# A change to a kernel

A Trainium2 kernel in Tile. Each change is traced through the code before it is run; then its result is given, and at the end why.

## The inputs

From the reference program:

~~~python
kernel_name = 'mk_gnn_preln_d1_gnn_r8_49c34e'
_drawn_inputs = setup_inputs
def setup_inputs(seed: int=0):
    np.random.seed(seed)
    _w = jnp.asarray
    def _rec_inputs():
        import jax
        import jax.numpy as jnp
        _gk = jax.random.key(seed)
        x = -0.000202 + 1 * jax.random.normal(jax.random.fold_in(_gk, 1), (12500, 128), jnp.float32)
        _s = jax.random.randint(jax.random.fold_in(_gk, 2), (200000,), 0, 12500, jnp.int32)
        _d = jax.random.randint(jax.random.fold_in(_gk, 3), (200000,), 0, 12500, jnp.int32)
        _loop = jnp.arange(12500, dtype=jnp.int32)
        src = jnp.concatenate([_s, _d, _loop])
        dst = jnp.concatenate([_d, _s, _loop])
        _o = jnp.argsort(dst, stable=True)
        src = src[_o]
        dst = dst[_o]
        edge_attr_64 = 0.000155561 + 1.00019 * jax.random.normal(jax.random.fold_in(_gk, 11), (412500, 64), jnp.float32)
        return (x, src, dst, edge_attr_64)
    x, src, dst, edge_attr_64 = _rec_inputs()
    def _L0_gnn_setup():
        import jax, jax.numpy as jnp
        import numpy as np
        N_NODES, N_EDGES = (6250, 75000)
        NODE_DIM, EDGE_DIM = (128, 64)
        H, HD = (4, 32)
        key = jax.random.key(seed)
        k = jax.random.split(key, 6)
        node_features = jax.random.normal(k[0], (N_NODES, NODE_DIM), jnp.float32)
        edge_indices = jax.random.randint(k[1], (2, N_EDGES), 0, N_NODES, jnp.int32)
        edge_features = jax.random.normal(k[2], (N_EDGES, EDGE_DIM), jnp.float32)
        W_node = jax.random.normal(k[3], (H * HD, NODE_DIM), jnp.float32) / np.sqrt(NODE_DIM).astype(np.float32)
        W_edge = jax.random.normal(k[4], (H * HD, EDGE_DIM), jnp.float32) / np.sqrt(EDGE_DIM).astype(np.float32)
        a = jax.random.normal(k[5], (H, 3 * HD), jnp.float32)
        return {'node_features': node_features, 'edge_indices': edge_indices, 'edge_features': edge_features, 'W_node': W_node, 'W_edge': W_edge, 'a': a}
    _L0_gnn_all = _L0_gnn_setup()
    _L0_gnn_in = {k: v for k, v in _L0_gnn_all.items() if k in ('W_node', 'W_edge', 'a')}
    del _L0_gnn_all
    return {'x': x, 'src': src, 'dst': dst, 'edge_attr_64': edge_attr_64, 'L0_gnn_W_node': _L0_gnn_in['W_node'], 'L0_gnn_W_edge': _L0_gnn_in['W_edge'], 'L0_gnn_a': _L0_gnn_in['a']}
def setup_inputs(seed=0):
    import zlib
    import numpy as np
    out = dict(_drawn_inputs(seed))
    spreads = {}
    factors = {}
    for name, (base, spread) in spreads.items():
        noise = np.random.default_rng([zlib.crc32(name.encode()), seed]).standard_normal(out[name].shape)
        drawn = base * np.exp(spread * noise) if base else spread * noise
        out[name] = jnp.asarray(drawn.astype(out[name].dtype))
    for name, factor in factors.items():
        out[name] = (out[name] * factor).astype(out[name].dtype)
    return out
~~~

## The kernel

This version passes the check below. Parts that the changes do not touch are left out, as marked.

~~~python
from contextlib import ExitStack
import concourse.bass as bass
import concourse.tile as tile
from concourse import mybir
from concourse.bass import ds
from concourse.masks import make_identity
from concourse._compat import with_exitstack
F32 = mybir.dt.float32
BF16 = mybir.dt.bfloat16
I32 = mybir.dt.int32
U8 = mybir.dt.uint8
AF = mybir.ActivationFunctionType
OP = mybir.AluOpType
AX = mybir.AxisListType
ENG = mybir.EngineType
P = 128
N = 12500
D = 128
E = 412500
K = 64
H = 4
HD = D // H
T = 7
CE = T * P
CT = 2 * T
NCH = -(-E // CE)
LAST = -(-(E - (NCH - 1) * CE) // P)
SB = 4
CB = 2 * SB - 1
NBT = -(-NCH // CB)
ALONE = 4
NSC = -(-(NCH + CB) // 2)
NC2 = NSC * 2
HALF = 4 * P
MB = 2
MC = MB * CB
W = 32
G = 4
RING = 3
AHEAD = 4
EARLY = 5
NB = -(-N // P)
NQ = NB * (P // W)
GB = 7
XB = 9
LOOSE = 4
RAW = (T * CB, 2 * XB)
XS = 3
R = 2 * SB * H
NQT = P // R
AW = HD + 3
HB = HD + 1
EROW = H * AW
ROW = EROW + H
SPLIT = 2 * AW
RUN = (G - 1) * ROW + SPLIT
BUF = max(CE, MC * 2 * AW, CB * H * AW)
BANKS = 2
BIG = 2.0**100
ROWSEMS = 8
WIDE = ROW * 4
NODE = H * 4
LEVELS = 5
RINGS = 8192
RL = 32
SPROWS = 96
ACTROWS = 64
EVERY = 4
EPS = 1e-5
def tiles_of(c):
    return 0 if c >= NCH else T if c < NCH - 1 else LAST
def rows_of(c, t):
    return min(P, E - c * CE - t * P)
def chunk_of(b):
    return min(b * CB, NCH)
def by_row(b):
    return (2 if b % EVERY == 0 else 1) if LOOSE < b < NBT - 1 else 0
def merges():
    pairs = [(b, b + MB - 1) for b in range(0, NBT - ALONE, MB)]
    return pairs + [(b, b) for b in range(len(pairs) * MB, NBT)]
def merge_of(b):
    return next((i, j) for i, j in merges() if i <= b <= j)
def chunks_of(first, last):
    return chunk_of(last + 1) - chunk_of(first)
def parts():
    got, b0 = [], 0
    for n in [GB] * (NB // GB - 1) + [GB // 2, GB - GB // 2]:
        last = (b0 + n) * P + 2 * W
        b = next((b for _, b in merges() if chunk_of(b + 1) * CE * N >= last * E), NBT - 1)
        got.append((b0, n, b if b0 + n < NB else NBT - 1))
        b0 += n
    return got
def groups_of(n):
    if n <= 4:
        return [(0, n, 0)]
    return [(0, 4, 0), (n - 4, 4, n - 4)]
# ... lines 97 to 109 left out
):
    nc = tc.nc
    NG = -(-NC2 // P)
    const = ctx.enter_context(tc.tile_pool(name="const", bufs=1))
    dram = ctx.enter_context(tc.tile_pool(name="dram", bufs=1, space=bass.MemoryType.DRAM))
    padded = dram.tile([NB * P + 1, ROW], F32, name="table")
    table = padded[:NB * P, :]
    table_b = padded.bitcast(U8).rearrange("n c -> (n c)")
    near = dram.tile([NB * P, H], F32, name="near")
    near_b = near.bitcast(U8).rearrange("n c -> (n c)")
    pens = dram.tile([NC2, CE + 1], F32, name="pens")
    ident = const.tile([P, P], F32, name="ident")
    make_identity(nc, ident)
    rsame = const.tile([P, W], F32, name="rsame")
    tsel = const.tile([P, P // W], F32, name="tsel")
    riota = const.tile([P, W], F32, name="riota")
    nc.gpsimd.iota(riota, pattern=[[1, W]], base=0, channel_multiplier=0,
                   allow_small_or_imprecise_dtypes=True)
    eps = const.tile([P, 1], F32, name="eps")
    nc.gpsimd.memset(eps, EPS)
    rcol = const.tile([P, 1], F32, name="rcol")
    pid_c = const.tile([P, 1], I32, name="pid_c")
    nc.gpsimd.iota(pid_c, pattern=[[0, 1]], base=0, channel_multiplier=1)
    floor = const.tile([P, NC2], F32, name="floor")
    acc = const.tile([P, NQ, AW], F32, name="acc")
    spared = [0]
    def spare(n):
        spared[0] += n
        return acc.rearrange("p q d -> p (q d)")[:, spared[0] - n:spared[0]]
    lastm = const.tile([P, NC2, 2], F32, name="lastm")
    new = const.tile([P, NC2], F32, name="new")
    shared = const.tile([P, NC2], I32, name="shared")
    q0 = shared[0:1, :]
    row_at = shared[P // 2:P // 2 + NBT - 3, :2 * P]
    least_b = const.tile([1, NC2], I32, name="least_b")
    wa3 = const.tile([P, SB, R], F32, name="wa3")
    ext = const.tile([P, NG, 2], F32, name="ext")
    base = const.tile([1, NC2], F32, name="base")
    bad = const.tile([1, NC2], F32, name="bad")
    left_row = bad[:, :NSC]
    logits = const.tile([P, T, R], F32, name="logits")
    nc.gpsimd.memset(logits, 0.0)
    pen_sb = const.tile([R, CE + 1], F32, name="pen_sb")
    nc.gpsimd.memset(pen_sb, 0.0)
    total = const.tile([1, 1], I32, name="total")
    lw = const.tile([P, CB, W * H], F32, name="lw")
    power = const.tile([P, LEVELS], I32, name="power")
    for k in range(LEVELS):
        nc.vector.memset(power[:, k:k + 1], W >> (k + 1))
    gate = const.tile([P, 1], F32, name="gate")
    carry_m = const.tile([P, 1], F32, name="carry_m")
    nc.gpsimd.memset(carry_m, 0.0)
    carry = const.tile([P, AW - 1], F32, name="carry")
    nc.gpsimd.memset(carry, 0.0)
    near_sems = [tc.alloc_semaphore(f"near{k}") for k in range(2)]
    near_done = [0, 0]
    late_sems, late_done = [tc.alloc_semaphore("late")], [0]
    row_sems = [tc.alloc_semaphore(f"rows{k}") for k in range(ROWSEMS)]
    row_done = [0] * ROWSEMS
    lone_sems = [tc.alloc_semaphore(f"lone{k}") for k in range(ROWSEMS)]
    lone_done = [0] * ROWSEMS
    indices = ctx.enter_context(tc.tile_pool(name="indices", bufs=AHEAD))
    opening = ctx.enter_context(tc.tile_pool(name="ring0", bufs=1))
    second = ctx.enter_context(tc.tile_pool(name="ring1", bufs=1))
    def index(b):
        t = indices.tile([P, CB, 2, T], I32, name="ends")
        nc.sync.dma_start(t.rearrange("p q w t -> p (q w t)"), ends[:, chunk_of(b) * 2 * T:(chunk_of(b) + CB) * 2 * T])
        return t
    with (
        tc.manual_schedule(),
        tc.tile_pool(name="prep3", bufs=2) as p3,
        tc.tile_pool(name="prep1", bufs=1) as p1,
        tc.tile_pool(name="prep2", bufs=2) as p2,
        tc.tile_pool(name="prep_ps1", bufs=1, space=bass.MemoryType.PSUM) as pp1,
        tc.tile_pool(name="prep_ps", bufs=2, space=bass.MemoryType.PSUM) as pps,
    ):
        early = [index(b) for b in range(2)]
        raw = [opening.tile([P, T * CB, ROW], F32, name="hs"), second.tile([P, T * CB, ROW], F32, name="hs")]
# ... lines 188 to 193 left out
        wn = p1.tile([P, D], F32, name="wn")
        nc.scalar.dma_start(wn, w_node)
        we = p1.tile([P, 2, K], F32, name="we")
        for s in range(2):
            nc.scalar.dma_start(we[:, s, :], w_edge)
        ac = p1.tile([P, 3], F32, name="ac")
        nc.scalar.dma_start(ac, a_col)
        first = p1.tile([P, 1], F32, name="first")
        nc.scalar.activation(first, eps, AF.Sqrt)
        pid = p1.tile([P, 1], I32, name="pid")
        nc.vector.tensor_copy(pid, pid_c)
        pr = p1.tile([P, 2], I32, name="pr")
        nc.vector.tensor_scalar(pr[:, 0:1], pid, W - 1, None, op0=OP.bitwise_and)
        nc.vector.tensor_scalar(pr[:, 1:2], pid, 5, None, op0=OP.arith_shift_right)
        prf = p1.tile([P, 2], F32, name="prf")
# ... lines 209 to 216 left out
        tn = p1.tile([P, NB, H], F32, name="tn")
        loaded = []
        def load_extents():
            for g in range(NG):
                n = min(P, NC2 - g * P)
                dch = p3.tile([P, XB, D], F32, name="xg", bufs=5).rearrange("p b d -> p (b d)")[:, :CE].bitcast(I32)
                nc.sync.dma_start(dch[:n, :], dstc[g * P:g * P + n, :])
                loaded.append(dch)
        def lines():
            t = p3.tile([P, XB, D], F32, name="xg", bufs=5).rearrange("p b d -> p (b d)")
            return t[:, :NC2], t[:, NC2:2 * NC2]
        def extent(g):
            n = min(P, NC2 - g * P)
            dch = loaded[g]
            pen = p3.tile([P, XB, ROW], F32, name="rows").rearrange("p b d -> p (b d)")[:, :CE + 1]
            rise = p3.tile([P, XB, D], F32, name="xg", bufs=5).rearrange("p b d -> p (b d)")[:, :CE - 1].bitcast(I32)
            nc.vector.memset(pen[:, ::CE], -BIG)
            nc.vector.tensor_tensor(rise[:n, :], dch[:n, 1:], dch[:n, :CE - 1], op=OP.subtract)
            nc.vector.tensor_scalar(pen[:n, 1:CE], rise[:n, :], 0.0, -BIG, op0=OP.not_equal, op1=OP.mult)
            nc.sync.dma_start(pens[g * P:g * P + n, :], pen[:n, :])
            nc.vector.tensor_reduce(ext[:n, g, 0:1], dch[:n, :], AX.X, OP.min)
            nc.vector.tensor_reduce(ext[:n, g, 1:2], rise[:n, :], AX.X, OP.min)
# ... lines 239 to 242 left out
        def load_rows(b0, n):
# ... lines 244 to 248 left out
            else:
                full = min(n, (N - b0 * P) // P)
                s.x = p3.tile([P, XB, D], F32, name="xg", bufs=5)
# ... lines 252 to 257 left out
            s.stats = p2.tile([P, XB, 2, 3], F32, name="stats", bufs=5)
# ... lines 259 to 264 left out
        def measure(u):
            s = u.s
            for i in range(u.i0, u.i0 + u.m):
                nc.vector.bn_stats(s.stats[:, i, :, :].rearrange("p a b -> p (a b)"), s.x[:, i, :])
            if u is not s.units[-1]:
                return
            n = s.n
            tot = p2.tile([P, XB, 2], F32, name="tot", bufs=5)
            nc.vector.tensor_tensor(tot[:, :n, :], s.stats[:, :n, 0, 1:], s.stats[:, :n, 1, 1:], op=OP.add)
            dif = p2.tile([P, XB], F32, name="dif", bufs=5)
# ... lines 275 to 279 left out
        def root(s):
            n = s.n
            s.rstd = p2.tile([P, XB], F32, name="rstd", bufs=5)
            nc.scalar.activation(s.rstd[:, :n], s.var, AF.Sqrt, bias=eps, scale=1.0 / D)
            rooted.append(s)
        def deviate(s):
            n = s.n
            nc.vector.reciprocal(s.rstd[:, :n], s.rstd[:, :n])
            s.shift = p2.tile([P, XB], F32, name="shift", bufs=5)
            nc.vector.scalar_tensor_tensor(s.shift[:, :n], s.mean2, -0.5, s.rstd[:, :n], op0=OP.mult, op1=OP.mult)
        def normalize(u):
            s = u.s
            u.hn = p2.tile([P, XS, D], F32, name="hn", bufs=3)
            for i in range(u.m):
                k = slice(u.i0 + i, u.i0 + i + 1)
                if i == XS - 1 and u.i0 < 2 * XS:
                    nc.vector.tensor_scalar(u.hn[:, i, :], s.x[:, k, :].rearrange("p b d -> p (b d)"),
                                            s.rstd[:, k], s.shift[:, k], op0=OP.mult, op1=OP.add)
                else:
                    nc.scalar.activation(u.hn[:, i, :], s.x[:, k, :].rearrange("p b d -> p (b d)"), AF.Identity,
                                         scale=s.rstd[:, k], bias=s.shift[:, k])
        def turn(u):
            pt = pps.tile([P, XS, P], F32, name="pt")
            for i in range(u.m):
                nc.tensor.transpose(pt[:, i, :], u.hn[:, i, :], ident)
            u.pt = pt
        def keep_turned(u):
            u.hT = p2.tile([P, XS, P], F32, name="hT", bufs=3)
            nc.vector.tensor_scalar(u.hT[:, :u.m, :], u.pt[:, :u.m, :], 0.0, None, op0=OP.max)
        def project(u):
            u.ph = pps.tile([P, XS, ROW], F32, name="ph")
            for i in range(u.m):
                nc.tensor.matmul(u.ph[:, i, :], u.hT[:, i, :], wall, start=True, stop=True)
        def keep_rows(u):
            s = u.s
            if u is s.units[0] and not s.raw:
                s.rows = p3.tile([P, XB, ROW], F32, name="rows")
            rows = s.rows[:, u.i0:u.i0 + u.m, :]
            nc.scalar.copy(rows, u.ph[:, :u.m, :])
            nc.vector.memset(rows[:, :, :EROW].rearrange("p b (h k) -> p b h k", h=H)[:, :, :, HD:HD + 2], 1.0)
            return s if u is s.units[-1] and not s.raw else None
        def write(s):
            nc.scalar.dma_start(table[s.b0 * P:(s.b0 + s.n) * P, :].rearrange("(b p) c -> p b c", p=P),
                                s.rows[:, :s.n, :])
            nc.vector.tensor_copy(tn[:, s.b0:s.b0 + s.n, :], s.rows[:, :s.n, EROW:])
        def keep_near():
            pn = pp1.tile([NB, H, P], F32, name="pn")
            for h in range(H):
                nc.tensor.transpose(pn[:, h, :], tn[:, :, h], ident)
            turned = p1.tile([NB, P, H], F32, name="turned")
            nc.scalar.copy(turned.rearrange("b p h -> b h p"), pn)
            nc.sync.dma_start(near.rearrange("(b p) h -> b (p h)", p=P), turned.rearrange("b p h -> b (p h)"))
# ... lines 332 to 335 left out
        def load_next():
            if len(groups) < len(sizes):
                s = load_rows(starts[len(groups)], sizes[len(groups)])
                groups.append(s)
                units.extend(s.units)
# ... lines 341 to 351 left out
        a_diag = p1.tile([P, 3, H], F32, name="a_diag")
        nc.vector.tensor_tensor(a_diag, ac[:, :, None].to_broadcast([P, 3, H]),
                                tsel[:, None, :].to_broadcast([P, 3, H]), op=OP.mult)
        pw = pp1.tile([P, D], F32, name="pw")
# ... lines 356 to 358 left out
        pa = pp1.tile([P, 2 * H], F32, name="pw")
# ... lines 360 to 362 left out
        def edge_matrix():
            pe = pp1.tile([P, H], F32, name="pw")
            nc.tensor.matmul(pe, we.rearrange("p s k -> p (s k)"), a_diag[:, 2, :], start=True, stop=True)
            for s in range(2):
                for j in range(SB - s):
                    at = (2 * j + s) * H
                    nc.vector.tensor_copy(wa3[s * K:(s + 1) * K, j, at:at + H], pe[s * K:(s + 1) * K, :])
        def chunk_ranges():
# ... lines 371 to 374 left out
            pb = [pp1.tile([P, NC2], F32, name=f"pb{k}") for k in range(2)]
# ... lines 376 to 421 left out
        while k < len(units):
# ... lines 423 to 434 left out
            if k + 2 < len(units):
                turn(units[k + 2])
                u = units[k + 2]
                if u is u.s.units[-1]:
                    load_next()
            full = keep_rows(units[k]) if 0 <= k else None
            for _ in range(1 if k < whole - 4 else 3):
                if done < min(k + ahead + 1, len(units)) and (done < whole or k >= whole - 4):
                    measure(units[done])
                    done += 1
# ... lines 445 to 458 left out
    work = stack.enter_context(tc.tile_pool(name="work", bufs=1))
    rings = [opening, second, stack.enter_context(tc.tile_pool(name="ring2", bufs=1))]
    ps = stack.enter_context(tc.tile_pool(name="ps", bufs=1, space=bass.MemoryType.PSUM))
    bank = ps.tile([P, T * R + W + GB * 4 + MC * 2 + (LEVELS - 1) * T * CB], F32, name="exr")
# ... lines 463 to 467 left out
    z_ps = ps.tile([2 * R, CE], F32, name="z")
    nc.scalar.copy(rows_ps, riota)
    hot = work.tile([P, T, CB, W], F32, name="hot")
    away = work.tile([P, CB * T], I32, name="away")
    odd = work.tile([P, CB * T], I32, name="odd")
    pick = work.tile([P, T, CB, W * H // 2], F32, name="pick")
    class Batch:
        pass
    def load(s):
        c0 = s.c0
        s.eft = work.tile([P, SB, CE], F32, name="eft")
        full = CB // 2
        nc.sync.dma_start(s.eft[:, :full, :], ef[c0 * K:c0 * K + full * P, :].rearrange("(j p) e -> p j e", p=P))
        nc.sync.dma_start(s.eft[:K, full, :], ef[c0 * K + full * P:(c0 + CB) * K, :])
    def load_near(s):
        _, at = nc.values_load_multi_w_load_instructions(
            least_b[0:1, s.c0:s.c0 + s.chunks], engines=[ENG.SP], min_val=0, max_val=(NB * P - W) * NODE,
            skip_runtime_bounds_check_because="a dst is at most N, and N + W at most NB * P")
        for i, v in enumerate(at):
            by_itself(nc.sync.dma_start(
                lw[:, i, :].bitcast(U8),
                near_b[ds(v, W * NODE)].rearrange("(o c) -> o c", o=1).to_broadcast([P, W * NODE])),
                f"near{s.b}", near_sems, near_done, s.b % 2)
    def spread(s):
        landed(nc.scalar, f"near{s.b}", near_sems, near_done, s.b % 2, lw[:, :, :])
        n = W * H // 2
        nc.scalar.copy(pick[:, :, :s.chunks, :], lw[:, None, :s.chunks, :n].to_broadcast([P, T, s.chunks, n]))
    def choose(s):
# ... lines 496 to 501 left out
        for k in range(LEVELS):
            n = W * H >> (k + 1)
            bit = (bits_ps[:, k, :] if k < LEVELS - 1 else odd).rearrange("p (q t) -> p t q", t=T)[:, :, :s.chunks]
            if k:
                more = pick[:, :, :s.chunks, n:2 * n]
            else:
                more = lw[:, None, :s.chunks, n:].to_broadcast([P, T, s.chunks, n])
            nc.vector.copy_predicated(pick[:, :, :s.chunks, :n], bit[:, :, :, None].to_broadcast([P, T, s.chunks, n]), more)
    def open_rows(s):
        s.hs = raw[s.b] if s.b < 2 else rings[s.b % RING].tile([P, T * CB, ROW], F32, name="hs")
        s.left = P * by_row(s.b)
    def clear_rows(s):
        s.tiles = []
        for t in range(T):
            for q in range(s.chunks):
                if t >= tiles_of(s.c0 + q) or rows_of(s.c0 + q, t) < P:
                    nc.vector.memset(s.hs[:, t * CB + q, :], 0.0)
                if t < tiles_of(s.c0 + q) and t * CB + q >= (RAW[s.b] if s.b < 2 else by_row(s.b)):
                    s.tiles.append((t, q))
    def gather(s, behind=None):
        if behind is not None:
            hold = nc.gpsimd.memset(gate, 0.0)
            tc.add_manual_dep(hold.ins, behind.ins.name,
                              mybir.DependencyInfo(mybir.DependencyClass.Sync, mybir.DependencyReason.DATA))
        for t, q in s.tiles:
            n = rows_of(s.c0 + q, t)
            load = nc.gpsimd.indirect_dma_start(
                out=s.hs[:n, t * CB + q, :], out_offset=None, in_=table[:, :],
                in_offset=bass.IndirectOffsetOnAxis(ap=s.ends[:n, q, 0, t:t + 1], axis=0))
            if s.b == NBT - 1 and t >= EARLY:
                by_itself(load, "late", late_sems, late_done, 0)
            else:
                by_itself(load, f"rows{s.b}", row_sems, row_done, s.b % ROWSEMS)
    def by_itself(load, group, sems, done, k):
        load.then_inc(sems[k], 16)
        done[k] += 16
        tc.add_to_no_dep_group(group, load.ins)
        tc.no_tile_sem_insts.add(load.ins.name)
    def row_by_row(s, engine, kind, n):
        last = s.left
        s.left = max(0, last - n)
        some = last - s.left
        while last > s.left:
            first = max(s.left, last - RL, (last - 1) // P * P)
            _, at = nc.values_load_multi_w_load_instructions(
                row_at[s.b - 2:s.b - 1, first:last], engines=[kind], min_val=0, max_val=(NB * P - 1) * WIDE,
                skip_runtime_bounds_check_because="a src is below N, and N at most NB * P")
            for i, v in enumerate(at, first):
                by_itself(engine.dma_start(s.hs[i % P:i % P + 1, i // P, :].bitcast(U8),
                                           table_b[ds(v, WIDE)].rearrange("(o c) -> o c", o=1)),
                          f"lone{s.b}", lone_sems, lone_done, s.b % ROWSEMS)
            last = first
        return n - some
    def landed(engine, group, sems, done, k, *what):
        wait = engine.wait_ge(sems[k], done[k], synchronizes=[engine.lower_ap(w) for w in what])
        tc.declare_no_dep(wait.ins, group=group, reason="the semaphore counts these loads")
        tc.declare_fence(wait.ins, group=group)
    def load_pen(s):
        s.pen = pen_sb
        rows = pens[s.c0:s.c0 + CB, :]
        nc.sync.dma_start(s.pen[:CB * H, :], rows[:, None, :].to_broadcast([CB, H, CE + 1]))
    def own_half(s, product):
        tc.add_to_no_dep_group(f"z{s.b}", product.ins)
        return product
    def on_half(s, step):
        tc.declare_no_dep(step.ins, group=f"z{s.b + 1}", reason="the next batch has the other 32 partitions")
        tc.add_manual_dep(step.ins, s.made.ins.name, mybir.DependencyInfo(mybir.DependencyClass.Sync, mybir.DependencyReason.DATA))
    def begin(s):
        s.z = z_ps[s.b % 2 * R:(s.b % 2 + 1) * R, :]
        for part in (slice(0, HALF), slice(HALF, CE)):
            for j in range(SB):
                n = P if 2 * j + 1 < CB else K
                s.made = own_half(s, nc.tensor.matmul(s.z[:, part], wa3[:n, j, :], s.eft[:n, j, part],
                                                      start=(j == 0), stop=(j == SB - 1)))
    def mark(s):
        s.hot = hot
        if s.b == NBT - 1:
            s.hot = work.tile([P, SB, CE], F32, name="eft").rearrange("p j e -> p (j e)")[
                :, :T * CB * W].rearrange("p (t q r) -> p t q r", q=CB, r=W)
        dk = work.tile([P, CB * T], I32, name="dk")
        dst = s.ends[:, :, 1, :]
        nc.vector.tensor_scalar(dk.rearrange("p (q t) -> p q t", t=T), dst, W - 1, None, op0=OP.bitwise_and)
        key = work.tile([P, CB * T], F32, name="key")
# ... lines 585 to 592 left out
    def weigh(s, before):
        if s.b:
            landed(nc.vector, f"rows{s.b}", row_sems, row_done, s.b % ROWSEMS,
                   s.hs[:, RAW[1] if s.b == 1 else by_row(s.b):EARLY * CB if s.b == NBT - 1 else T * CB, :],
                   *([s.ends[:, :, :, :]] if s.b < NBT - 1 else []))
        if by_row(s.b):
            landed(nc.vector, f"lone{s.b}", lone_sems, lone_done, s.b % ROWSEMS, s.hs[:, :by_row(s.b), :])
        zst = work.tile([P, T, R], F32, name="zst")
        att = work.tile([P, BUF], F32, name="a")[:R, :CE]
        up = ps.tile([P, BANKS * 512], F32, name="up")[:R, :CE]
        own = s.hs[:, :, :EROW].rearrange("p (t q) (h k) -> p t q h k", t=T, h=H)[:, :, :s.chunks, :, AW - 1]
        def grouped(what, g):
            return what.rearrange("r (t g i) -> r g t i", g=NQT, i=R)[:, g, :, :]
        for t0, t1 in ((0, EARLY), (EARLY, T)) if s.b == NBT - 1 else ((0, T),):
            if t0:
                landed(nc.vector, "late", late_sems, late_done, 0, s.hs[:, EARLY * CB:, :], s.ends[:, :, :, :])
            e0, e1 = t0 * P, t1 * P
            nc.vector.tensor_tensor(logits[:, t0:t1, :s.chunks * H].rearrange("p t (q h) -> p t q h", h=H),
                                    own[:, t0:t1], pick[:, t0:t1, :s.chunks, :H], op=OP.add)
            nc.vector.transpose(zst[:, t0:t1, :].rearrange("p t i -> p (t i)"),
                                logits[:, t0:t1, :].rearrange("p t i -> p (t i)"))
            for g in range(NQT):
                on_half(s, nc.vector.tensor_tensor(grouped(att, g)[:, t0:t1, :], grouped(s.z, g)[:, t0:t1, :],
                                                   zst[g * R:(g + 1) * R, t0:t1, :], op=OP.add))
            z = s.z[:, e0:e1]
            on_half(s, nc.vector.scalar_tensor_tensor(z, att[:, e0:e1], 0.2, att[:, e0:e1], op0=OP.mult, op1=OP.max))
            if before:
                collect(before, 0)
            on_half(s, nc.vector.tensor_tensor_scan(up[:, e0:e1], s.pen[:, e0:e1], z, up[:, e0 - 1:e0] if e0 else 0.0,
                                                    op0=OP.add, op1=OP.max))
        m = work.tile([P, BUF], F32, name="m")[:R, :CE]
        nc.vector.tensor_tensor_scan(m[:, ::-1], s.pen[:, CE:0:-1], up[:, ::-1], 0.0, op0=OP.add, op1=OP.max)
        on_half(s, nc.vector.tensor_tensor(att, s.z, m, op=OP.subtract))
        both = work.tile([P, 2, T, R], F32, name="both")
        for g in range(NQT):
            nc.scalar.activation(both[g * R:(g + 1) * R, 0, :, :], grouped(att, g), AF.Exp)
        if before:
            collect(before, 1)
        for g in range(NQT):
            nc.vector.scalar_tensor_tensor(both[g * R:(g + 1) * R, 1, :, :], grouped(s.pen[:, 1:], g), -1.0 / BIG,
                                           grouped(m, g), op0=OP.mult, op1=OP.mult)
        nc.vector.transpose(ex_ps.rearrange("p t r -> p (t r)"), both[:, 0, :, :].rearrange("p t r -> p (t r)"))
        nc.vector.transpose(zst.rearrange("p t r -> p (t r)"), both[:, 1, :, :].rearrange("p t r -> p (t r)"))
        nc.vector.tensor_copy(own, zst[:, :, :s.chunks * H].rearrange("p t (q h) -> p t q h", h=H))
    def scatter(s):
        by_chunk = s.hs[:, :, :EROW].rearrange("p (t q) k -> p q t k", q=CB)
        flat = s.hs.rearrange("p i c -> p (i c)")
        s.sums = []
        if s.chunks < CB:
            scatter_few(s, by_chunk)
            return
        for g in range(2):
            for q in range(G * g, min(G * (g + 1), s.chunks)):
                rows = by_chunk[:, q, :, :].rearrange("p t (h k) -> p t h k", h=H)[:, :, :, :HB]
                nc.vector.tensor_tensor(
                    rows, rows, ex_ps[:, :, q * H:(q + 1) * H, None].to_broadcast([P, T, H, HB]), op=OP.mult)
            q0 = g * (G - 1)
            pa = ps.tile([P, RUN], F32, name="pa", bufs=3)
            s.sums.append(pa)
            for t in range(T):
                at = (t * CB + q0) * ROW + g * SPLIT
                scattered[s.b] = nc.tensor.matmul(pa, s.hot[:, t, q0:q0 + G, :].rearrange("p q r -> p (q r)"), flat[:, at:at + RUN],
                                 start=(t == 0), stop=(t == T - 1))
    def scatter_few(s, by_chunk):
        for q in range(s.chunks):
# ... lines 658 to 660 left out
            if q % G == 0:
                pa = ps.tile([P, RUN], F32, name="pa", bufs=3)
# ... lines 663 to 669 left out
    def collect(s, g):
        pa = s.sums[g]
        step = G - 1 if s.chunks == CB else G
        first, last = merge_of(s.b)
        if s.b == first and g == 0:
            n = chunks_of(first, last)
            if s.b < NBT - 1:
                r = work.tile([P, AW * (MC + 1)], F32, name="r")
            else:
                r = pick.rearrange("p t q n -> p (t q n)")
            merged[first] = r[:, :AW * (n + 1)].rearrange("p (d c) -> p d c", d=AW)
        for q in range(g * step, min(g * step + G, s.chunks)):
            at = 1 + s.c0 - chunk_of(first) + q
            row = (q - g * step) * W
            for h in range(H):
                k = (q - g * (G - 1)) * ROW + h * AW - g * SPLIT
                if s.chunks < CB:
                    k = h * AW
                if k < 0 or k + AW > RUN:
                    continue
                to = merged[first][h * W:(h + 1) * W, :, at]
                nc.scalar.copy(to, pa[row:row + W, k:k + AW])
    def merge(c0, n, r):
        flat = (AW - 1) * (n + 1)
        f = ps.tile([P, BANKS * 512], F32, name="up")[:, :flat].rearrange("p (d c) -> p d c", d=AW - 1)
        nc.vector.memset(f[:, :, 0], 0.0)
        m = r[:, AW - 1, 1:n + 1]
        run = work.tile([P, MC + 1], F32, name="run")
        nc.vector.tensor_copy(run[:, 0:1], carry_m)
        mc = work.tile([P, MC], F32, name="mc")
# ... lines 700 to 703 left out
        dif = work.tile([P, 2, MC], F32, name="dif")
# ... lines 705 to 708 left out
        scale = work.tile([P, MC], F32, name="scale")
# ... lines 710 to 714 left out
        val = work.tile([P, CE], F32, name="up")[:, :flat].rearrange("p (d c) -> p d c", d=AW - 1)
# ... lines 716 to 719 left out
        put = work.tile([P, BUF], F32, name="a")[:, :MC * 2 * AW].rearrange("p (c j d) -> p c j d", c=MC, j=2)
# ... lines 721 to 735 left out
    def load_chunks(g):
        n = min(P, NC2 - g * P)
        dch = work.tile([P, CE], I32, name="up")
        nc.sync.dma_start(dch[:n, :], dstc[g * P:g * P + n, :])
        return dch[:n, :]
    def highest(g, dch):
        n = min(P, NC2 - g * P)
        nc.vector.memset(ext[:, g, 1:2], 0.0)
        nc.vector.tensor_reduce(ext[:n, g, 1:2], dch, AX.X, OP.max)
    def count_windows():
        far = work.tile([P, NG], I32, name="far")
        nc.vector.tensor_tensor(far, ext[:, :, 1], ext[:, :, 0], op=OP.subtract)
        nc.vector.tensor_scalar(far, far, 5, None, op0=OP.arith_shift_right)
        more = work.tile([P, NG], F32, name="more")
        nc.vector.tensor_copy(more, far)
        row = ps.tile([P, RUN], F32, name="pa", bufs=3)[:1, :NC2]
        for g in range(NG):
            n = min(P, NC2 - g * P)
            nc.tensor.matmul(row[:, g * P:g * P + n], more[:n, g:g + 1], ident[:n, :n], start=True, stop=True)
        return row
    def add_windows(row):
        both = work.tile([1, NC2], F32, name="both")
# ... lines 758 to 760 left out
        sum_f = work.tile([1, 1], F32, name="sum_f")
        nc.vector.tensor_reduce(sum_f, left_row, AX.X, OP.add)
        need = work.tile([P, CE], F32, name="up")[0:1, :NC2]
        nc.vector.memset(need, 0.0)
        for b0, n, b in parts():
            c = chunk_of(b + 1)
            if c < NCH:
                nc.vector.memset(need[:, c:c + 1], float((b0 + n) * (P // W)))
        nc.vector.tensor_tensor(both, q0, need, op=OP.is_lt)
        more_f = work.tile([1, 1], F32, name="more_f")
        nc.vector.tensor_reduce(more_f, both, AX.X, OP.add)
        nc.vector.tensor_scalar(more_f, more_f, 1.0, None, op0=OP.min)
        nc.vector.tensor_tensor(total, more_f, sum_f, op=OP.max)
    held_x = {}
    def load_part(pool, b0, n):
        full = min(n, (N - b0 * P) // P)
        xg = pool.tile([P, GB, D], F32, name="xg")
        nc.sync.dma_start(xg[:, :full, :], x[b0 * P:(b0 + full) * P, :].rearrange("(b p) d -> p b d", p=P))
        if full < n:
            nc.vector.memset(xg[:, full, :], 0.0)
            nc.sync.dma_start(xg[:N - (b0 + full) * P, full, :], x[(b0 + full) * P:N, :])
        return xg
    def finish(pool, psum, tag, em, b0, n, by_act=False):
        q = slice(b0 * 4, (b0 + n) * 4)
        full = min(n, (N - b0 * P) // P)
        left = N - (b0 + full) * P
        xg = held_x.pop(b0, None)
        if xg is None:
            xg = load_part(pool, b0, n)
        em = em[:, :n * 4]
        nc.scalar.activation(em, acc[:, q, AW - 1], AF.Exp, scale=-1.0)
        rest = pool.tile([P, GB * 4], F32, name="rest")[:, :n * 4]
# ... lines 793 to 796 left out
        wgt = pool.tile([P, BUF], F32, name="a")[:, :GB * 4 * HD].rearrange("p (q d) -> p q d", d=HD)
# ... lines 798 to 800 left out
        po = psum.tile([P, 2, 512], F32, name=tag)[:, :, :2 * GB * HD].rearrange("p k (h b d) -> p k h b d", h=2, d=HD)
# ... lines 802 to 812 left out
        def store():
            nc.sync.dma_start(out[b0 * P:(b0 + full) * P, :].rearrange("(b p) d -> p b d", p=P), xg[:, :full, :])
            if full < n:
                nc.scalar.dma_start(out[(b0 + full) * P:N, :], xg[:left, full, :])
# ... lines 817 to 832 left out
    def rows_late(s):
# ... lines 834 to 837 left out
        both = ps.tile([P, BANKS * 512], F32, name="up")
        more = ps.tile([P, RUN], F32, name="pa", bufs=3)
        turned = {}
        for u in range(n // XS + 1):
            if u * XS < n:
                hn = spare(XS * D).rearrange("p (i d) -> p i d", d=D)
                for i in range(XS):
                    k = slice(u * XS + i, u * XS + i + 1)
                    if i == XS - 1:
                        nc.vector.tensor_scalar(hn[:, i, :], s.x[:, k, :].rearrange("p b d -> p (b d)"),
                                                s.rstd[:, k], shift[:, k], op0=OP.mult, op1=OP.add)
                    else:
                        nc.scalar.activation(hn[:, i, :], s.x[:, k, :].rearrange("p b d -> p (b d)"), AF.Identity,
                                             scale=s.rstd[:, k], bias=shift[:, k])
                pt = (more if u % 2 else both)[:, :XS * P]
                for i in range(XS):
                    nc.tensor.transpose(pt[:, i * P:(i + 1) * P], hn[:, i, :], ident)
                turned[u] = spare(XS * P)
                nc.vector.tensor_scalar(turned[u], pt, 0.0, None, op0=OP.max)
            if u:
# ... lines 858 to 862 left out
                nc.vector.memset(rows[:, :, :EROW].rearrange("p b (h k) -> p b h k", h=H)[:, :, :, HD:HD + 2], 1.0)
    batches = {}
    def batch(b):
        if b not in batches:
            s = batches[b] = Batch()
            s.b = b
            s.c0 = chunk_of(b)
            s.chunks = chunk_of(b + 1) - s.c0
        return batches[b]
    stores = []
    def close(s, now):
        first, last = merge_of(s.b)
        if s.b != last:
            return
        merge(chunk_of(first), chunks_of(first, last), merged.pop(first))
        for b0, n, behind in parts():
            if behind == last:
                stores.append(finish(work, ps, "up", em_ps, b0, n, now + 1 < NBT))
    with tc.manual_schedule():
        for k in range(AHEAD):
            batch(k).ends = early[k]
        load_near(batch(0))
        batch(0).hs = raw[0]
        load_pen(batch(0))
        load(batch(0))
        open_rows(batch(1))
        clear_rows(batch(1))
        gather(batch(1))
        begin(batch(0))
        load(batch(1))
        spread(batch(0))
        choose(batch(0))
        begin(batch(1))
        measure_late(batch(1))
        for b in range(NBT - 1):
            s = batch(b)
            batches.pop(b - 2, None)
            before = batches[b - 1] if 1 <= b else None
            if AHEAD <= b + 3 < NBT:
                batch(b + 3).ends = index(b + 3)
            load_near(batch(b + 1))
            if before and merge_of(b - 1)[1] == b - 1:
                for b0, n, behind in parts():
                    if behind == b - 1 and not held_x:
                        held_x[b0] = load_part(work, b0, n)
            if b:
                gather(batch(b + 1), scattered.get(b - 2))
            if b + 2 < NBT:
                load(batch(b + 2))
            if b + 2 < NBT:
                open_rows(batch(b + 2))
            if b:
                more = max(SPROWS, batch(b + 1).left)
                more = row_by_row(batch(b + 1), nc.sync, ENG.SP, more)
                if b + 2 < NBT:
                    row_by_row(batch(b + 2), nc.sync, ENG.SP, min(more, max(0, batch(b + 2).left - ACTROWS)))
            weigh(s, before)
            load_pen(batch(b + 1))
            mark(s)
            for store in stores:
                store()
            stores.clear()
            if b == 4 + NG:
                add_windows(counts)
            scatter(s)
            if b == 0:
                rows_late(batch(1))
            spread(batch(b + 1))
            if before:
                close(before, b)
            dch = load_chunks(b - 2) if 0 <= b - 2 < NG else None
            choose(batch(b + 1))
            if dch is not None:
                highest(b - 2, dch)
            if b == NBT - 2:
                mark(batch(b + 1))
            if b + 2 < NBT:
                begin(batch(b + 2))
            if b == 2 + NG:
                counts = count_windows()
            if b == 1:
                nc.scalar.copy(acc.rearrange("p q d -> p (q d)"), carry_m.to_broadcast([P, NQ * AW]))
            if b + 2 < NBT:
                clear_rows(batch(b + 2))
                row_by_row(batch(b + 2), nc.scalar, ENG.Activation, ACTROWS)
        s, before = batch(NBT - 1), batch(NBT - 2)
        for store in stores:
            store()
        stores.clear()
        for b0, n, behind in parts():
            if behind == s.b:
                held_x[b0] = load_part(work, b0, n)
        for g in range(2):
            collect(before, g)
        weigh(s, None)
        scatter(s)
        close(before, NBT - 2)
        for g in range(2):
            collect(s, g)
        close(s, NBT - 1)
        for store in stores:
            store()
    stack.close()
    stack = ctx.enter_context(ExitStack())
    work = stack.enter_context(tc.tile_pool(name="rest", bufs=1))
    ps = stack.enter_context(tc.tile_pool(name="rest_ps", bufs=1, space=bass.MemoryType.PSUM))
    def window():
        down = work.tile([1, NSC], F32, name="down")
        nc.gpsimd.iota(down, pattern=[[-1, NSC]], base=NSC, channel_multiplier=0,
                       allow_small_or_imprecise_dtypes=True)
        neg_big = work.tile([P, 1], F32, name="neg_big")
        nc.vector.memset(neg_big, -BIG)
        ones = work.tile([1, P], F32, name="ones")
        nc.vector.memset(ones, 1.0)
        rsum = work.tile([P, P // W, W], F32, name="rsum")
        nc.vector.tensor_copy(rsum, rsame[:, None, :].to_broadcast([P, P // W, W]))
        tn = work.tile([P, NB, H], F32, name="tn")
        nc.sync.dma_start(tn, table[:, EROW:].rearrange("(b p) h -> p b h", p=P))
        tq = work.tile([P, NQ], F32, name="tq")
        for s in range(P // W):
            ptn = ps.tile([P, NB], F32, name="pz")
# ... lines 984 to 988 left out
        hit = work.tile([1, NSC], F32, name="hit")
        nc.vector.scalar_tensor_tensor(hit, left_row, 0.0, down, op0=OP.is_gt, op1=OP.mult)
        first = work.tile([1, 1], F32, name="first")
        nc.vector.tensor_reduce(first, hit, AX.X, OP.max)
        sel = work.tile([1, NSC], F32, name="sel")
        nc.vector.tensor_scalar(sel, down, first, None, op0=OP.is_equal)
        got = work.tile([1, 3], F32, name="got")
# ... lines 996 to 1000 left out
        start = work.tile([1, 2], F32, name="start")
        nc.vector.scalar_tensor_tensor(start, got[:, 0:1].to_broadcast([1, 2]), float(W), got[:, 1:3],
                                       op0=OP.mult, op1=OP.add)
        none = work.tile([1, 1], F32, name="none")
        nc.vector.tensor_scalar(none, first, 0.0, 1e6, op0=OP.is_equal, op1=OP.mult)
        nc.vector.tensor_scalar(start, start, none, None, op0=OP.add)
        vals = work.tile([1, 3], I32, name="vals")
        nc.vector.tensor_scalar(first, first, -1.0, float(NSC), op0=OP.mult, op1=OP.add)
        nc.vector.tensor_scalar(vals[:, 0:1], first, float(NSC - 1), None, op0=OP.min)
        low = work.tile([1, 2], F32, name="low")
# ... lines 1011 to 1016 left out
        eft = work.tile([P, CE], F32, name="eft")
        nc.sync.dma_start(eft, ef.rearrange("(s p) e -> s p e", p=P)[ds(sc, 1), :, :].rearrange("o p e -> p (o e)"))
        by_step = ends.rearrange("p (s c w t) -> p s c w t", c=2, w=2, t=T)
        src_w = work.tile([P, CT], I32, name="src_w")
        dw = work.tile([P, CT], I32, name="dst_w")
# ... lines 1022 to 1024 left out
        hs = work.tile([P, CT, ROW], F32, name="hs")
# ... lines 1026 to 1030 left out
        pst = ps.tile([P, 2], F32, name="pz")
        nc.tensor.matmul(pst, ones, start, start=True, stop=True)
        stc = work.tile([P, 2], F32, name="stc")
        nc.vector.tensor_copy(stc, pst)
        rel = work.tile([P, 2, T], F32, name="rel")
        nc.vector.tensor_tensor(rel, dw.rearrange("p (c t) -> p c t", c=2),
                                stc[:, :, None].to_broadcast([P, 2, T]), op=OP.subtract)
        far = work.tile([P, 2, T], F32, name="far")
# ... lines 1039 to 1042 left out
        key_w = work.tile([P, CT], F32, name="key_w")
        nc.vector.tensor_tensor(key_w, far.rearrange("p c t -> p (c t)"), dw, op=OP.add)
        sti = work.tile([P, 2], I32, name="sti")
        nc.vector.tensor_copy(sti, stc)
        nc.vector.tensor_scalar(sti, sti, W - 1, None, op0=OP.bitwise_and)
        rem = work.tile([P, 2], F32, name="rem")
        nc.vector.tensor_copy(rem, sti)
        mask = work.tile([P, 2, 2], F32, name="mask")
        nc.vector.tensor_scalar(mask[:, :, 0], rem, rcol, None, op0=OP.is_le)
        nc.vector.tensor_scalar(mask[:, :, 1], rem, rcol, None, op0=OP.is_gt)
        hmask = work.tile([P, 2, H, 2], F32, name="hmask")
        nc.vector.tensor_tensor(hmask, mask[:, :, None, :].to_broadcast([P, 2, H, 2]),
                                tsel[:, None, :, None].to_broadcast([P, 2, H, 2]), op=OP.mult)
        hot = work.tile([P, CT, W], F32, name="hot")
        nc.vector.tensor_tensor(hot, riota[:, None, :].to_broadcast([P, CT, W]),
                                key_w[:, :, None].to_broadcast([P, CT, W]), op=OP.is_equal)
        pen = work.tile([P, CT, W], F32, name="pen")
        nc.scalar.activation(pen, hot, AF.Identity, scale=BIG, bias=neg_big)
        pz = ps.tile([P, CE], F32, name="pz2")
        for part in (slice(0, HALF), slice(HALF, CE)):
            nc.tensor.matmul(pz[:W, part], wa3[:, 0, :], eft[:, part], start=True, stop=True)
        ze = work.tile([W, CE], F32, name="ze")
        nc.vector.tensor_copy(ze, pz[:W, :])
        pzt = ps.tile([P, T, W], F32, name="pz")
        for t in range(T):
            nc.tensor.transpose(pzt[:, t, :], ze[:, t * P:(t + 1) * P], ident[:W, :W])
        z = work.tile([P, CT, H], F32, name="z")
# ... lines 1070 to 1074 left out
        pt = ps.tile([P, 4, P], F32, name="pt")
# ... lines 1076 to 1078 left out
        hot_t = work.tile([P, 4, P], F32, name="hot_t")
        nc.scalar.copy(hot_t, pt)
        fade = work.tile([P, 2, 2], F32, name="fade")
        d = work.tile([P, 2, 2, H, 2], F32, name="d")
        for c in range(2):
            g = work.tile([P, T, H, W], F32, name="g")
# ... lines 1085 to 1087 left out
            pg = ps.tile([P, T * P], F32, name="pg")
            for i in range(T):
                nc.tensor.transpose(pg[:, i * P:(i + 1) * P], g[:, i, :, :].rearrange("p h r -> p (h r)"), ident)
            zmax = work.tile([P, 1], F32, name="zmax")
# ... lines 1092 to 1094 left out
            u = work.tile([P, 2], F32, name="u")
            nc.vector.scalar_tensor_tensor(u, tt, zmax, mask[:, c, :], op0=OP.add, op1=OP.mult)
            tm = work.tile([P, 2, 2], F32, name="tm")
# ... lines 1098 to 1104 left out
        dr = work.tile([P, 2, 2 * H], F32, name="dr")
        nc.vector.tensor_reduce(dr, d.rearrange("p c k h j -> p c (k h) j"), AX.X, OP.add)
        pe = ps.tile([P, CT + 2, 2 * H], F32, name="pe")
# ... lines 1108 to 1110 left out
        bd = work.tile([P, 2, 4, 2 * H], F32, name="bd")
        nc.vector.tensor_tensor(bd, ptm[:, :, None, :].to_broadcast([P, 2, 4, 2 * H]),
                                tsel[:, None, :, None].to_broadcast([P, 2, 4, 2 * H]), op=OP.mult)
        for i, (c, f, w, u) in enumerate(groups):
            end = groups[i + 1][1] if i + 1 < len(groups) and groups[i + 1][0] == c else T
            nc.tensor.matmul(pe[:, c * T + f:c * T + end, :].rearrange("p t k -> p (t k)"),
                             hot_t[:w * W, i, :], bd[:w * W, c, :end - f, :].rearrange("p t k -> p (t k)"),
                             start=True, stop=True)
        att = work.tile([P, CT, H], F32, name="att")
# ... lines 1120 to 1125 left out
        pa = ps.tile([P, 2, H * AW], F32, name="pa")
        pas = work.tile([P, 2, H * AW], F32, name="pas")
        t2 = ps.tile([P, 2, AW], F32, name="pt")
# ... lines 1129 to 1141 left out
        for c in range(2):
            cols = acc[:, ds(q[c], 2), :AW - 1]
            t3 = work.tile([P, 2, AW - 1], F32, name="t3")
# ... lines 1145 to 1149 left out
        rest = work.tile([1, 1], F32, name="left")
        nc.vector.tensor_reduce(rest, left_row, AX.X, OP.max)
        done = work.tile([1, 1], I32, name="done")
        nc.vector.tensor_scalar(done, rest, 0.0, None, op0=OP.is_le)
        rounds = nc.values_load(done[0:1, 0:1], min_val=0, max_val=1)
        with tc.For_i(0, rounds, 1):
            for b0 in range(0, NB, GB):
                finish(work, ps, "pg", ps.tile([P, GB * 4], F32, name="pz"), b0, min(GB, NB - b0))()
# ... lines 1158 to 1160 left out
def kernel(x, src, dst, edge_attr_64, L0_gnn_W_node, L0_gnn_W_edge, L0_gnn_a):
# ... lines 1162 to 1164 left out
    def padded(v, fill):
        full = np.full((NC2 * CE,) + v.shape[1:], fill, v.dtype)
        full[:E] = v
        return full
# ... lines 1169 to 1171 left out
    arrays = {
# ... lines 1173 to 1175 left out
        "lone": np.ascontiguousarray(
            s[2 * CB:(NBT - 1) * CB].reshape(NBT - 3, CB, T, P)[:, :2, 0, :]).reshape(NBT - 3, 2 * P),
        "dstc": d.reshape(NC2, CE),
        "ef": np.ascontiguousarray(f).reshape(NC2 * K, CE),
# ... lines 1180 to 1185 left out
    args = [nc.dram_tensor(f"in_{k}", v.shape, mybir.dt.from_np(v.dtype), kind="ExternalInput").ap()
            for k, v in arrays.items()]
    args.append(nc.dram_tensor("out_0", (N, D), F32, kind="ExternalOutput").ap())
# ... lines 1189 to 1193 left out
~~~

## The check

Each version is built for the chip and then run in the instruction-level simulator with its race detector on. The run must end, and the outputs must be finite and agree with the reference within bounds. A version can fail by a data race, a semaphore race, a deadlock, NaN or inf, wrong values, a read of memory that it has not written, or a refusal by the build. The simulator fills memory that was never written with NaN and refuses most reads of bytes that still belong to an earlier tile. Tile gives a tile its slot at its first write; tiles of one tag take their slots in the order in which the code first writes them, while other ready work may be reordered; a deadlock over slots is found when the kernel is built.

## Change 1, to the kernel above

~~~diff
--- before.py
+++ after.py
@@ -897,7 +897,8 @@
         for b in range(NBT - 1):
             s = batch(b)
             batches.pop(b - 2, None)
-            before = batches[b - 1] if 1 <= b else None
+            before = batches[b - 1] if 1 <= b <= NBT - ALONE else None
+            soon = b >= NBT - ALONE
             if AHEAD <= b + 3 < NBT:
                 batch(b + 3).ends = index(b + 3)
             load_near(batch(b + 1))
@@ -942,21 +943,25 @@
                 counts = count_windows()
             if b == 1:
                 nc.scalar.copy(acc.rearrange("p q d -> p (q d)"), carry_m.to_broadcast([P, NQ * AW]))
+            if soon:
+                for b0, n, behind in parts():
+                    if behind == b and not held_x:
+                        held_x[b0] = load_part(work, b0, n)
+                for g in range(2):
+                    collect(s, g)
+                close(s, b)
             if b + 2 < NBT:
                 clear_rows(batch(b + 2))
                 row_by_row(batch(b + 2), nc.scalar, ENG.Activation, ACTROWS)
-        s, before = batch(NBT - 1), batch(NBT - 2)
+        s = batch(NBT - 1)
         for store in stores:
             store()
         stores.clear()
         for b0, n, behind in parts():
             if behind == s.b:
                 held_x[b0] = load_part(work, b0, n)
-        for g in range(2):
-            collect(before, g)
         weigh(s, None)
         scatter(s)
-        close(before, NBT - 2)
         for g in range(2):
             collect(s, g)
         close(s, NBT - 1)
~~~

### Trace

1. The diff, hunk by hunk.
 - Loop head: `before` becomes None for b above NBT - ALONE, and `soon = b >= NBT - ALONE` is new. This touches `collect(before, …)` inside `weigh`, the early `load_part`, and `close(before, b)`.
 - Loop tail, added block: under `soon`, an optional `load_part` (tag "xg"), `collect(s, g)` (PSUM tag "pa", tag "r"), and `close(s, b)` (`merge` and `finish`: "up" in both pools, "a", "run", "mc", "dif", "scale", `carry`, `acc`, `em_ps`). It stands before `clear_rows` and the Activation `row_by_row`.
 - Epilogue: `before`, its two collects and `close(before, NBT - 2)` go.

2. Constants. CE = 896, NCH = 461, CB = 7, NBT = 66, NBT - ALONE = 62. `merges()` gives (0,1) to (60,61), then (62,62), (63,63), (64,64), (65,65). So `soon` holds at b = 62, 63, 64, and `before` exists for b = 1 to 62.

3. Is each batch collected exactly once and merged exactly once, in order?
 - Trip b = 1: before = 0; nothing differs.
 - Trip b = 30: before = 29, its pair (28,29) closes; nothing differs.
 - b = 62: before = 61; `weigh(s, before)` collects 61, `close(before, b)` merges (60,61), then the tail collects and merges 62.
 - b = 63: before None; the tail takes 63. b = 64: the tail takes 64. The epilogue takes 65.
 The order 61, 62, 63, 64, 65 keeps `carry` and `carry_m` in chunk order. No batch is doubled or dropped.

4. Does any Python name fail? `batches.pop(b - 2, None)` at b = 62 removes 60, and `batches[61]` remains. `s.sums` is set by `scatter(s)` earlier in the same trip. `merged[first]` is created at g == 0 and popped in `close`. The epilogue no longer names batch 64, and `weigh(s, None)` guards both collects by `if before:`. All names are bound.

5. PSUM tag "pa" has 3 slots and each scatter takes two. Say batch 61 holds A and B.
 - scatter(62) takes C and A. A is freed by `collect(before, 0)`, written earlier in `weigh(62)`.
 - scatter(63) takes B and C. B was read by collect(61, 1), C by the tail collect of 62.
 - scatter(64) takes A and B, both read by tail collects of 62 and 63.
 - The last batch has 461 - 455 = 6 chunks, so `if q % G == 0` allocates two more, C and A, already collected.
 Every release is written before the first write that needs it, so there is no slot cycle.

6. Could the tail collect read `pa` too early? It now follows its own scatter in the same trip. `nc.scalar.copy(to, pa[row:row + W, k:k + AW])` reads bytes that `nc.tensor.matmul(pa, …)` writes; neither is put in a no-dependency group (only `z`, `near`, `rows`, `lone`, `late` are), so Tile's tracking orders them. ScalarE may read PSUM. The tensor queue has begun `begin(batch(b + 2))` meanwhile, but that writes `z_ps`, in other banks. The bank count is exr 1, z 2, up 2, pa 3, which is 8, one tile never sharing a bank with another. A PSUM collision, which the Trainium skill says arises per bank and quadrant, is therefore excluded here.

7. Tag "r" (one slot). r of (60,61) is first written at b = 60's batch and last read in `merge`, written in trip 62 before the tail. r of 62 is then first written in the tail and read by its own merge, and so for 63 and 64. Batch 65 uses `pick`, last read by `weigh(65)`, ahead of `collect(s, g)` in the epilogue. The slots turn over in written order.

8. Tag "xg" and `held_x`. `parts()` needs 33k + 2.36 chunks for a part ending at 7k blocks. k = 13 needs 431.4, so behind = 61; the part (91, 3) needs last = 12096, about 445.5 chunks, so behind = 63; (94, 4) has behind = 65.
 - b = 62: the early branch loads part 84, `close(before, 62)` pops it, and its store is queued.
 - Tail of 62: no part has behind 62.
 - b = 63: `store()` runs after `mark(s)`; the tail then loads part 91 and `close(63)` consumes it.
 - b = 64: that store runs; the tail has no part.
 - Epilogue: part 94 is loaded.
 Is a load ever written ahead of the store that frees its slot? Were the load at the head of 63, yes; it is at the tail, after `store()`, so the slot is free by then. For part 91 `full` is 3, so all rows are written by the DMA.

9. Does `finish` for 91 see complete rows of `acc`? It runs after `merge` of batch 63, exactly the bound `parts()` computes. The `now + 1 < NBT` flag is 64 < 66, true, where the old call gave 65 < 66, also true.

10. Moving `merge` into the tail, behind `choose(batch(b + 1))`, `mark(batch(65))` and `begin` and ahead of the next batch's `weigh`, `mark` and `scatter`: shared memory includes the `exr` bank (`bits_ps`, `em_ps`) and PSUM "up". `bits_ps` is consumed inside `choose`; `em_ps` is written and read in `finish`. "up" of `weigh` has its last printed read in the `m` scan, and the merge's "up" comes after, then the next weigh's. `pick` holds batch b + 1's values until `weigh(b + 1)`; the printed lines of merge and finish do not write it. Lines of `merge`, `finish` and `choose` are partly left out, and no verdict rests on them. In the printed lines the move only shifts complete lifetimes.

11. The eft slot: at b = 64 `mark(65)` puts `s.hot` into it, until scatter(65). The tail of 64 takes no "eft" tile. Closed.

12. Hand-made semaphores. The Activation `row_by_row(batch(64), …)` at b = 62 is now behind the tail on the scalar queue. Can a cycle form? Its `lone` increments are awaited by `weigh(64)` in trip 64. The tail of 62 waits for scatter(62) and weigh(62), whose `lone` loads were issued in trip 61 or before. Nothing in the tail of 62 waits for trip 64. For batch 65 `by_row` is 0, so no lone load exists. Counts in `lone_done`, `row_done` and `near_done` are built in the same program order, and the split by `s.left` is unchanged, as SP's share for batch 64 is still taken before the scalar share.

13. `hs` reuse: ring slots are last read by `scatter`, not by `collect`, so `clear_rows` and `gather(batch(b + 1), scattered.get(b - 2))` keep their conditions. The removed epilogue calls carried no wait on these semaphores; `weigh` has its own `landed` calls.

14. Weighing. No tag, shape or operand is new, so space is unchanged. The riskiest new access is the tail `load_part` at b = 63 into the single "xg" slot; it is closed by `store()` standing earlier in that trip. Next is the tail collect on "pa", closed by the tracked matmul dependency. The left-out lines of merge and finish are the remaining uncertainty. The forecast is that the version passes.

Verdict before the run: it passes the check (chance of passing: 88 in 100).

### Result

The version passed the check. It also gave the right result on a Trainium2 chip.

## Why change 1 passed

A near version deadlocked:

~~~text
DeadlockException: Deadlock detected!
Tile xg_50949 (needed by I-50950, InstDMACopy from kernel.py::778) is waiting for a slot of tag 'xg' (without tag= or offset=, a tile's tag is its name) of pool 'work' (bufs=1); all of that tag's slots are held by xg_50010.
If the tiles on a line above must be live at the same time, raise bufs= for their tag or give some of them another tag.
  line 1190, in kernel: with tile.TileContext(nc) as tc:
~~~

From that version to this one:

~~~diff
--- before.py
+++ after.py
@@ -903,7 +903,8 @@
                 batch(b + 3).ends = index(b + 3)
             load_near(batch(b + 1))
-            for b0, n, behind in parts():
-                if (before and behind == b - 1 or soon and behind == b) and not held_x:
-                    held_x[b0] = load_part(work, b0, n)
+            if before and merge_of(b - 1)[1] == b - 1:
+                for b0, n, behind in parts():
+                    if behind == b - 1 and not held_x:
+                        held_x[b0] = load_part(work, b0, n)
             if b:
                 gather(batch(b + 1), scattered.get(b - 2))
@@ -944,4 +945,7 @@
                 nc.scalar.copy(acc.rearrange("p q d -> p (q d)"), carry_m.to_broadcast([P, NQ * AW]))
             if soon:
+                for b0, n, behind in parts():
+                    if behind == b and not held_x:
+                        held_x[b0] = load_part(work, b0, n)
                 for g in range(2):
                     collect(s, g)
~~~

The place most easily broken is the single "xg" slot of pool `work` (bufs=1). Part 84 (7 blocks) has behind 61, part 91 (3 blocks) has behind 63. Trip 62 loads part 84 at its head, and `close(before, b)` there runs `finish`, whose store is only appended to `stores`. That store is written in trip 63, after `mark(s)`, and reads the tile. `close(s, b)` now merges 63 in trip 63 itself, so part 91's load must also come in that trip.

The kernel writes it in the tail, `if behind == b and not held_x:`, below the `store()` loop, so the earlier tile's last reader precedes the new tile's first write.

The near version loaded at the trip's head, `soon and behind == b`. `held_x` was already empty, because it is popped in `finish`, so it did not stop the load. The build reported a tile waiting for 'xg' with its slot held by xg_50010, likely part 84's tile and part 91's load, as the message names no part. In the kernel before the change, part 91 was loaded at the head of trip 64, after trip 63's `store()`. The new `collect` calls stay safe because Tile orders them behind `scatter`'s matmuls.

The trace in hindsight. Step 8 decided it: it placed the load behind `store()` and foresaw that a load at the head of trip 63 would fail, as the near version's message shows. Step 12 is false in "SP's share for batch 64 is still taken before the scalar share": batch 64 has 256 such rows, SP takes at most 96 in trip 62, ScalarE 64, so at least 96 are left for SP in trip 63. The counts still follow program order. Step 10 could not read the left-out lines of `merge`, `finish` and `choose`; the pass settles that doubt for this run, and the chip run gave the right result.

To carry over. Under `tc.manual_schedule()`, when a change moves the closing of a batch into an earlier trip, check for each single-slot tag that the new load is written after the deferred store that last reads the old tile; a Python guard such as `held_x` may already be empty by then.
